# A change to a kernel

A Trainium2 kernel in raw Bass. Each change is traced through the code before it is run; then its result is given, and at the end why.

## The inputs

From the reference program:

~~~python
kernel_name = 'mk_prb_d1_jaxref_r8_b42707'
_drawn_inputs = setup_inputs
def setup_inputs(seed: int=0):
    np.random.seed(seed)
    _w = jnp.asarray
    def _L0_attn_setup():
        import jax, jax.numpy as jnp
        import numpy as np
        B, T, D, R = (4, 256, 128, 32)
        key = jax.random.key(seed)
        kx, ku = jax.random.split(key)
        x = jax.random.normal(kx, (B, T, D), dtype=jnp.float32)
        U = jax.random.normal(ku, (D, R), dtype=jnp.float32) * 0.05
        return {'x': x, 'U': U}
    _L0_attn_in = _L0_attn_setup()
    def _L0_ffn_setup():
        import jax, jax.numpy as jnp
        import numpy as np
        B, S, H = (4, 256, 128)
        E, K = (8, 2)
        I_R, I_S = (4 * H, 8 * H)
        CAP_FACTOR = 1.25
        SCALE = 1.0
        key = jax.random.key(seed)
        ks = jax.random.split(key, 9)
        std = 0.02
        return {'x': jax.random.normal(ks[0], (B, S, H), jnp.float32), 'router_w': std * jax.random.normal(ks[1], (E, H), jnp.float32), 'rg': std * jax.random.normal(ks[2], (E, H, I_R), jnp.float32), 'ru': std * jax.random.normal(ks[3], (E, H, I_R), jnp.float32), 'rd': std * jax.random.normal(ks[4], (E, I_R, H), jnp.float32), 'sg': std * jax.random.normal(ks[5], (H, I_S), jnp.float32), 'su': std * jax.random.normal(ks[6], (H, I_S), jnp.float32), 'sd': std * jax.random.normal(ks[7], (I_S, H), jnp.float32)}
    _L0_ffn_in = _L0_ffn_setup()
    _d = {'L0_attn_x': _L0_attn_in['x'], 'L0_attn_U': _L0_attn_in['U'], 'L0_ffn_router_w': _L0_ffn_in['router_w'], 'L0_ffn_rg': _L0_ffn_in['rg'], 'L0_ffn_ru': _L0_ffn_in['ru'], 'L0_ffn_rd': _L0_ffn_in['rd'], 'L0_ffn_sg': _L0_ffn_in['sg'], 'L0_ffn_su': _L0_ffn_in['su'], 'L0_ffn_sd': _L0_ffn_in['sd']}
    _x0 = _d['L0_attn_x']
    _d['L0_attn_x'] = jax.random.normal(jax.random.fold_in(jax.random.key(seed), 1), (4, 512, 128), dtype=_x0.dtype)
    del _x0
    return _d
def setup_inputs(seed=0):
    import zlib
    import numpy as np
    out = dict(_drawn_inputs(seed))
    spreads = {}
    factors = {'L0_attn_U': 8.0,
     'L0_ffn_router_w': 8.0,
     'L0_ffn_rg': 8.0,
     'L0_ffn_ru': 8.0,
     'L0_ffn_rd': 8.0,
     'L0_ffn_sg': 6.802,
     'L0_ffn_su': 6.762,
     'L0_ffn_sd': 6.765}
    for name, (base, spread) in spreads.items():
        noise = np.random.default_rng([zlib.crc32(name.encode()), seed]).standard_normal(out[name].shape)
        drawn = base * np.exp(spread * noise) if base else spread * noise
        out[name] = jnp.asarray(drawn.astype(out[name].dtype))
    for name, factor in factors.items():
        out[name] = (out[name] * factor).astype(out[name].dtype)
    return out
~~~

## The kernel

This version passes the check below. Parts that the changes do not touch are left out, as marked.

~~~python
from contextlib import ExitStack
import concourse.bass as bass
from concourse import mybir
ALU = mybir.AluOpType
ACT = mybir.ActivationFunctionType
AX_X = mybir.AxisListType.X
F32 = mybir.dt.float32
F32R = mybir.dt.float32r
BF16 = mybir.dt.bfloat16
I32 = mybir.dt.int32
P = 128
LN_EPS = 1e-5
RMS_EPS = 1.1920928955078125e-07
CAP_FACTOR = 1.25
TOP_K = 2
def moe_attention_kernel(nc, x_in, U_in, rw_in, rg_in, ru_in, rd_in, sg_in, su_in, sd_in, out):
    B, S, D = x_in.shape
    R = U_in.shape[1]
    E, _, IR = rg_in.shape
    IS = sg_in.shape[1]
    assert D == P and S == 512 and R == 32 and TOP_K == 2
    T = B * S
    NT = T // P
    TG = S // P
    CAP = max(int(CAP_FACTOR * T / E), 1)
    CR = IR // P
    CS = IS // P
    NO_SLOT = E * CAP
    TAIL = CAP - 2 * P
    assert 0 < TAIL <= P and E <= 8
    PASSES = [(0,), (1,), (2, 3)]
    pass_of = [i for i, gs in enumerate(PASSES) for _ in gs]
    assert len(pass_of) == B
    WARMING = 60
    EARLY = B - 1
    RW = D + 2
    XB = 5
    PARTS = 2
    WIDE = range(1, EARLY)
    NR = slice(3 * R, 3 * R + 4)
    def block_job(b):
        return b if b < EARLY else b + E
    def block_chunk(b):
        return CS * b if b < EARLY else CS * b + CR * E
    def expert_job(e):
        return EARLY + e
    def expert_chunk(e):
        return CS * EARLY + CR * e
    def wide_chunk(b, c):
        return CS * (b - WIDE[0]) + c
    def wide_of(q):
        w = q - block_chunk(WIDE[0])
        return w if 0 <= w < CS * len(WIDE) else None
    slots_dram = nc.dram_tensor("slots_dram", (E * CAP, RW), F32).ap()
    routed_dram = nc.dram_tensor("routed_dram", (2 * T, D), F32).ap()
    x_v = x_in.rearrange("b (t p) d -> b p t d", p=P)
    out_v = out.rearrange("b (t p) d -> b p t d", p=P)
    routed_v = routed_dram.rearrange("(k b t p) d -> k b p t d", k=2, b=B, p=P)
    with ExitStack() as ctx:
        def sb(name, shape, dt=F32):
            return ctx.enter_context(nc.sbuf_tensor(name, shape, dt))
        def sem(name):
            return ctx.enter_context(nc.semaphore(name))
        acc = sb("acc", [P, NT, D])
        row1 = sb("row1", [P, NT, RW + 1])
        row2 = sb("row2", [P, NT, RW])
        xn = row1[:, :, 2:RW]
        xn_ones = row1[:, :, 2:RW + 1]
        xnT_hi = sb("xnT_hi", [P, T], F32R)
        xnT_lo = sb("xnT_lo", [P, T], F32R)
        ident = sb("ident", [P, P])
        fill = sb("fill", [P, RW])
        minus_ones = sb("minus_ones", [P, P])
        tri = sb("tri", [P, P], BF16)
        ones_bf = sb("ones_bf", [P, P], BF16)
        ones_f = sb("ones_f", [P, P])
        e_ids = sb("e_ids", [P, E])
        e_ids_i = sb("e_ids_i", [P, E], I32)
        from_lo = sb("from_lo", [P, 1])
        minus_lo = sb("minus_lo", [P, 1])
        first_two = sb("first_two", [P, 1])
        last_two = sb("last_two", [P, 1])
        seg = sb("seg", [P, E * NT])
        slot0_i = sb("slot0_i", [P, E, NT], I32)
        slot0 = sb("slot0", [P, E, NT])
        slot_end = sb("slot_end", [P, E, NT])
        half = sb("half", [R, 4])
        rw_raw = sb("rw_raw", [E, D])
        rwT = sb("rwT", [P, 2 * B - 1, P // B], F32R)
        lgT = sb("lgT", [P, S])
        fold = sb("fold", [P, B, E])
        U_raw = sb("U_raw", [P, R])
        U_hi = sb("U_hi", [P, 3, R], F32R)
        U_lo = sb("U_lo", [P, 3, R], F32R)
        yL = sb("yL", [P, T], F32R)
        yR = sb("yR", [P, T], F32R)
        ysq = sb("ysq", [R, T])
        norm_parts = sb("norm_parts", [P, S], F32R)
        rden = sb("rden", [P, NT])
        stats = sb("stats", [P, NT, 6])
        mv = sb("mv", [P, NT, 2])
        ve = sb("ve", [P, 2, NT])
        root = sb("root", [P, 2, NT])
        nw_a = sb("nw_a", [P, 2, NT])
        nw_b = sb("nw_b", [P, 2, NT])
        nw_c = sb("nw_c", [P, 2, NT])
        rstd = sb("rstd", [P, 2, NT])
        nmr = sb("nmr", [P, NT])
        std = sb("std", [P, NT])
        rms = sb("rms", [P, NT])
        z = sb("z", [P, NT, E])
        z2 = sb("z2", [P, NT, E])
        key = sb("key", [P, NT, E])
        chosen = sb("chosen", [P, 2, NT, E])
        sel = sb("sel", [P, E, NT], BF16)
        m1 = sb("m1", [P, NT])
        m2 = sb("m2", [P, NT])
        i1 = sb("i1", [P, NT])
        i2 = sb("i2", [P, NT])
        e2 = sb("e2", [P, NT])
        e2p = sb("e2p", [P, NT])
        incl = sb("incl", [P, E, NT])
        pos = sb("pos", [P, E, NT])
        over = sb("over", [P, E, NT])
        slot = sb("slot", [P, E, NT])
        pick = sb("pick", [P, 2, NT, E])
        slot_f = sb("slot_f", [P, 2, NT])
        slot_i = sb("slot_i", [P, 2, NT], I32)
        sw_raw = sb("sw_raw", [P, 2, IS])
        sw_hi = sb("sw_hi", [P, 2, IS], F32R)
        sw_lo = sb("sw_lo", [P, 2, IS], F32R)
        sd = sb("sd", [P, CS, D])
        ew_raw = sb("ew_raw", [P, 2, 2, IR])
        ew_hi = sb("ew_hi", [P, 2, 2, IR], F32R)
        ew_lo = sb("ew_lo", [P, 2, 2, IR], F32R)
        rd = sb("rd", [P, 3, CR, D])
        xg = sb("xg", [P, XB, 3, RW])
        xgT_hi = sb("xgT_hi", [P, 2, CAP], F32R)
        xgT_lo = sb("xgT_lo", [P, 2, CAP], F32R)
        silu = sb("silu", [P, 2, S])
        hid_s = sb("hid_s", [P, 2, CS, S])
# ... lines 142 to 144 left out
        assert PARTS * S + CS * D <= T
        hid_hi, hid_lo = [t[:, 0:PARTS * S].rearrange("p (w i) -> p w i", w=PARTS) for t in (yL, yR)]
        sd_hi, sd_lo = [t[:, PARTS * S:PARTS * S + CS * D].rearrange("p (c d) -> p c d", c=CS)
                        for t in (yL, yR)]
        turned_out = sb("turned_out", [P, S])
        eo = sb("eo", [P, 2, 3, D])
        routed = [row1[:, :, 2:RW], row2[:, :, 2:RW]]
        bank = [ctx.enter_context(nc.psum_tensor(f"bank{i}", [P, 512], F32)) for i in range(8)]
        gate_b = [bank[0], bank[2]]
        up_b = [bank[1], bank[3]]
        down_b = [bank[4], bank[5]]
        turn_b = [bank[6], bank[7]]
        rw_ps = bank[4][:, 64:64 + E]
        assert 4 * E == P // B
        lg_ps = bank[5][:, 0:NT * E]
        rank_cols = slice(NT * 2 * E, NT * 3 * E)
        rank_ps = bank[5][:, rank_cols].rearrange("p (e t) -> p e t", e=E)
        tot_ps = bank[5][:, NT * 3 * E:NT * 4 * E]
        x_in_s = [sem(f"x_loaded{g}") for g in range(B)]
        rw_loaded, U_loaded = sem("rw_loaded"), sem("U_loaded")
        sw_loaded = [sem(f"sw_loaded{h}") for h in range(2)]
        sd_loaded = sem("sd_loaded")
        ew_loaded = [sem(f"ew_loaded{i}") for i in range(2)]
        rd_loaded = [sem(f"rd_loaded{i}") for i in range(3)]
        xg_loaded = [sem(f"xg_loaded{i}") for i in range(2)]
        slots_emptied = sem("slots_emptied")
        scattered = sem("scattered")
        eo_written = [sem(f"eo_written{i}") for i in range(2)]
        routed_loaded = [sem(f"routed_loaded{g}") for g in range(B)]
        row2_copied = sem("row2_copied")
        routed_zeroed = sem("routed_zeroed")
        out_written = sem("out_written")
        pool_step = sem("pool_step")
        consts = sem("consts")
        fill_set, fill_zeroed = sem("fill_set"), sem("fill_zeroed")
        ones_set = sem("ones_set")
        wgt_ready = sem("wgt_ready")
        dve_const = sem("dve_const")
        dve_step = sem("dve_step")
        ve_ready = sem("ve_ready")
        root_ready = sem("root_ready")
        rstd_ready, nmr_ready = sem("rstd_ready"), sem("nmr_ready")
        xn_ready = sem("xn_ready")
        xn_ready_act = sem("xn_ready_act")
        rwT_zeroed = sem("rwT_zeroed")
        rwT_turned, rwT_hi_s, rwT_ready = sem("rwT_turned"), sem("rwT_hi_s"), sem("rwT_ready")
        U_hi_s, U_ready = sem("U_hi_s"), sem("U_ready")
        xnT_turned, xnT_hi_s, xnT_ready = sem("xnT_turned"), sem("xnT_hi_s"), sem("xnT_ready")
        lgT_done, lgT_copied, lg_done = sem("lgT_done"), sem("lgT_copied"), sem("lg_done")
        y_done, y_hi_s, y_ready = sem("y_done"), sem("y_hi_s"), sem("y_ready")
        ysq_ready, n_done, nhi_ready = sem("ysq_ready"), sem("n_done"), sem("nhi_ready")
        norm_split, yL_ready = sem("norm_split"), sem("yL_ready")
        e2_asked, e2_ready = sem("e2_asked"), sem("e2_ready")
        sel_ready, rank_done = sem("sel_ready"), sem("rank_done")
        pos_ready = sem("pos_ready")
        slots_ready = sem("slots_ready")
        score_done, prob_ready = sem("score_done"), sem("prob_ready")
        att_done, att_added = sem("att_done"), sem("att_added")
        sw_hi_s, sw_ready = sem("sw_hi_s"), sem("sw_ready")
        ew_hi_s, ew_ready = sem("ew_hi_s"), sem("ew_ready")
        xg_turned, xg_hi_s, xg_ready = sem("xg_turned"), sem("xg_hi_s"), sem("xg_ready")
        chunk_done, silu_ready, hid_ready = sem("chunk_done"), sem("silu_ready"), sem("hid_ready")
        job_done = sem("job_done")
        sd_hi_s, sd_split = sem("sd_hi_s"), sem("sd_split")
        hid_hi_s, hid_split, parts_used = sem("hid_hi_s"), sem("hid_split"), sem("parts_used")
        out_copied = sem("out_copied")
        block_added, eo_ready = sem("block_added"), sem("eo_ready")
        summed = sem("summed")
        block = ctx.enter_context(nc.Block())
        @block.sync
        def _(sp):
            def load_expert_weights(e, s):
                sp.dma_start(ew_raw[:, s, 0, :], rg_in[e]).then_inc(ew_loaded[s], 16)
                sp.dma_start(ew_raw[:, s, 1, :], ru_in[e]).then_inc(ew_loaded[s], 16)
            def load_down(e, s):
                sp.dma_start(rd[:, s, :, :], rd_in[e].rearrange("(c p) d -> p c d", p=P)
                             ).then_inc(rd_loaded[s], 16)
            def load_slots(e, s):
                rows = slots_dram[e * CAP:(e + 1) * CAP, :]
                sp.dma_start(xg[:, e % XB, 0:2, :], rows[0:2 * P, :].rearrange("(p r) d -> p r d", r=2)
                             ).then_inc(xg_loaded[s], 16)
                sp.dma_start(xg[0:TAIL, e % XB, 2, :], rows[2 * P:CAP, :]).then_inc(xg_loaded[s], 16)
            def load_x(g):
                sp.dma_start(acc[:, TG * g:TG * g + TG, :], x_v[g]).then_inc(x_in_s[g], 16)
            def load_shared(h):
                cols = slice(IS // 2 * h, IS // 2 * (h + 1))
                sp.dma_start(sw_raw[:, 0, cols], sg_in[:, cols]).then_inc(sw_loaded[h], 16)
                sp.dma_start(sw_raw[:, 1, cols], su_in[:, cols]).then_inc(sw_loaded[h], 16)
            load_x(0)
            load_x(1)
            load_shared(0)
            for g in range(2, B):
                load_x(g)
            sp.dma_start(rw_raw[:, :], rw_in).then_inc(rw_loaded, 16)
            sp.dma_start(U_raw[:, :], U_in).then_inc(U_loaded, 16)
            load_shared(1)
# ... lines 241 to 284 left out
        def _(pool):
            steps = [0]
            def after(ins):
                steps[0] += 1
                ins.then_inc(pool_step, 1)
                pool.wait_ge(pool_step, steps[0])
            G = nc.gpsimd
# ... lines 292 to 316 left out
            for i in range(CS // 2):
                cols = slice(2 * P * i, 2 * P * (i + 1))
                pool.wait_ge(sw_hi_s, i + 1)
                G.tensor_tensor(sw_lo[:, :, cols], sw_raw[:, :, cols], sw_hi[:, :, cols].bitcast(F32),
                                ALU.subtract).then_inc(sw_ready, 1)
                if i == 1:
                    pool.wait_ge(U_hi_s, 1)
                    for j in range(3):
                        last = G.tensor_tensor(U_lo[:, j, :], U_raw[:, :], U_hi[:, j, :].bitcast(F32), ALU.subtract)
                    last.then_inc(U_ready, 1)
            pool.wait_ge(slots_emptied, 16)
# ... lines 328 to 332 left out
            for t in range(NT):
                for k, row in enumerate((row1, row2)):
                    G.indirect_dma_start(
                        slots_dram, bass.IndirectOffsetOnAxis(slot_i[:, k, t:t + 1], 0), row[:, t, 0:RW], None,
                        bounds_check=E * CAP - 1, oob_is_err=False).then_inc(scattered, 16)
            def split_weights(e):
                pool.wait_ge(ew_hi_s, 2 * (e + 1))
                G.tensor_tensor(ew_lo[:, e % 2, :, :], ew_raw[:, e % 2, :, :],
                                ew_hi[:, e % 2, :, :].bitcast(F32), ALU.subtract).then_inc(ew_ready, 1)
            def write_routed(e):
                pool.wait_ge(eo_ready, e + 1)
                for r in range(3):
                    n = P if r < 2 else TAIL
                    G.indirect_dma_start(
                        routed_dram, bass.IndirectOffsetOnAxis(xg[0:n, e % XB, r, 1:2].bitcast(I32), 0),
                        eo[0:n, e % 2, r, :], None,
                        bounds_check=2 * T - 1, oob_is_err=False).then_inc(eo_written[e % 2], 16)
            split_weights(0)
            split_weights(1)
            pool.wait_ge(routed_zeroed, 16)
            for e in range(1, E):
                if e + 1 < E:
                    split_weights(e + 1)
                write_routed(e - 1)
            write_routed(E - 1)
        @block.scalar
        def _(act):
            C = nc.scalar
            def root_of(gs):
                ts = slice(TG * gs[0], TG * (gs[-1] + 1))
                act.wait_ge(ve_ready, pass_of[gs[0]] + 1)
                C.activation(root[:, :, ts], ve[:, :, ts], ACT.Sqrt, scale=0.25).then_inc(root_ready, 1)
            def normalize(g):
                act.wait_ge(nmr_ready, pass_of[g] + 1)
                for t in range(TG * g + TG // 2, TG * g + TG):
                    last = C.activation(xn[:, t, :], acc[:, t, :], ACT.Identity, bias=nmr[:, t:t + 1],
                                        scale=rstd[:, 0, t:t + 1])
                last.then_inc(xn_ready_act, 1)
            def turned_hi(g):
                act.wait_ge(xnT_turned, g + 1)
                C.copy(xnT_hi[:, S * g:S * g + S], turn_b[g % 2][:, :]).then_inc(xnT_hi_s, 1)
            def y_hi(g):
                cols = slice(S * g, S * g + S)
                act.wait_ge(y_done, g + 1)
                C.copy(yL[0:3 * R, cols], turn_b[g % 2][0:3 * R, :])
                C.copy(yR[0:3 * R, cols], turn_b[g % 2][0:3 * R, :]).then_inc(y_hi_s, 1)
                C.activation(ysq[:, cols], turn_b[g % 2][0:R, :], ACT.Square).then_inc(ysq_ready, 1)
            def n_hi(g):
                act.wait_ge(n_done, g + 1)
                if g > 0:
                    act.wait_ge(y_ready, g)
                    act.wait_ge(yL_ready, g)
                C.copy(norm_parts[NR, :], turn_b[g % 2][NR, :]).then_inc(nhi_ready, 1)
            def n_left(g):
                act.wait_ge(norm_split, g + 1)
                C.activation(yL[NR, S * g:S * g + S], norm_parts[NR, :].bitcast(F32), ACT.Identity,
                             bias=first_two[NR, 0:1], scale=last_two[NR, 0:1]).then_inc(yL_ready, 1)
            def exps(b):
                for j in range(TG):
                    t = TG * b + j
                    act.wait_ge(score_done, t + 1)
                    if j == 0 and b >= 2:
                        act.wait_ge(att_done, 2 * (b - 1))
                    C.activation(probs[:, b % 2, j, :], bank[j][:, :], ACT.Exp, scale=2.0
                                 ).then_inc(prob_ready, 1)
            def silu_chunk(q, n):
                act.wait_ge(chunk_done, q + 1)
                if q >= 2 and wide_of(q - 2) is not None:
                    act.wait_ge(hid_split, wide_of(q - 2) + 1)
                elif q >= 2:
                    act.wait_ge(hid_ready, q - 1)
                C.activation(silu[:, q % 2, 0:n], gate_b[q % 2][:, 0:n], ACT.Silu).then_inc(silu_ready, 1)
            def split_hi(w):
                q = block_chunk(WIDE[0]) + w
                act.wait_ge(hid_ready, q + 1)
                if w >= PARTS:
                    act.wait_ge(parts_used, w - PARTS + 1)
                C.copy(hid_hi[:, w % PARTS, :], silu[:, q % 2, :]).then_inc(hid_hi_s, 1)
            def copy_out(b):
                act.wait_ge(parts_used, wide_chunk(b, CS - 1) + 1)
                if b > WIDE[0]:
                    act.wait_ge(job_done, block_job(b - 1) + 1)
                C.copy(turned_out[:, :], down_b[block_job(b) % 2][:, :]).then_inc(out_copied, 1)
            def round_weights(e, w):
                if w == 0:
                    act.wait_ge(ew_loaded[e % 2], 32 * (e // 2 + 1))
                    if e >= 2:
                        act.wait_ge(chunk_done, expert_chunk(e - 1))
                C.copy(ew_hi[:, e % 2, w, :], ew_raw[:, e % 2, w, :]).then_inc(ew_hi_s, 1)
            def slots_hi(e):
                act.wait_ge(xg_turned, e + 1)
                if e >= 2:
                    act.wait_ge(chunk_done, expert_chunk(e - 1))
                C.copy(xgT_hi[:, e % 2, :], turn_b[e % 2][:, 0:CAP]).then_inc(xg_hi_s, 1)
            def expert_out(e):
                act.wait_ge(job_done, expert_job(e) + 1)
                if e >= 2:
                    act.wait_ge(eo_written[e % 2], 48 * (e // 2))
                for r in range(3):
                    n = P if r < 2 else TAIL
                    last = C.activation(eo[0:n, e % 2, r, :], down_b[expert_job(e) % 2][0:n, D * r:D * r + D],
                                        ACT.Copy, scale=xg[0:n, e % XB, r, 0:1])
                last.then_inc(eo_ready, 1)
            def round_shared(i):
                cols = slice(2 * P * i, 2 * P * (i + 1))
                act.wait_ge(sw_loaded[2 * i * P // (IS // 2)], 32)
                C.copy(sw_hi[:, :, cols], sw_raw[:, :, cols]).then_inc(sw_hi_s, 1)
            root_of(PASSES[0])
            round_shared(0)
# ... lines 442 to 492 left out
            C.copy(sd_hi, sd[:, :, :]).then_inc(sd_hi_s, 1)
            for b in WIDE:
                for c in range(CS):
                    w = wide_chunk(b, c)
                    if w >= 1:
                        split_hi(w - 1)
                    silu_chunk(block_chunk(b) + c, S)
                    if c == 1 and b > WIDE[0]:
                        copy_out(b - 1)
                    if b == EARLY - 1:
                        if 3 <= c < 5:
                            round_weights(1, c - 3)
                        elif 5 <= c < 7:
                            slots_hi(c - 5)
            split_hi(wide_chunk(EARLY - 1, CS - 1))
            for e in range(E):
                for c in range(CR):
                    silu_chunk(expert_chunk(e) + c, CAP)
                    if e == 0 and c == 1:
                        copy_out(EARLY - 1)
                    if c == 1 and 1 <= e < E - 1:
                        slots_hi(e + 1)
                        round_weights(e + 1, 0)
                        round_weights(e + 1, 1)
                    if c == 1 and e >= 1:
                        expert_out(e - 1)
            for c in range(CS):
                silu_chunk(block_chunk(B - 1) + c, S)
                if c == 1:
                    expert_out(E - 1)
        @block.vector
        def _(dve):
            steps = [0]
            V = nc.vector
            def mark(ins):
                steps[0] += 1
                ins.then_inc(dve_step, 1)
            def settle():
                dve.wait_ge(dve_step, steps[0])
            def then(ins):
                mark(ins)
                settle()
            V.memset(fill[:, 0:1], 0.0)
            V.memset(fill[:, 2:RW], 0.0).then_inc(fill_zeroed, 1)
            V.memset(half[:, :], -0.5)
            V.memset(rwT[:, :, :].bitcast(F32), 0.0).then_inc(rwT_zeroed, 1)
            V.memset(ones_bf[:, :], 1.0).then_inc(ones_set, 1)
            V.memset(row1[:, :, RW:RW + 1], 1.0)
            def stats_of(g):
                dve.wait_ge(x_in_s[g], 16)
                for t in range(TG * g, TG * g + TG):
                    last = V.bn_stats(stats[:, t, :], acc[:, t, :])
                mark(last)
            def variances_of(gs):
                settle()
                ts = slice(TG * gs[0], TG * (gs[-1] + 1))
                for t in range(ts.start, ts.stop):
                    last = V.bn_aggr(mv[:, t, :], stats[:, t, :])
                then(last)
                V.tensor_scalar(ve[:, 0, ts], mv[:, ts, 1], LN_EPS, None, ALU.add)
                V.tensor_scalar(ve[:, 1, ts], mv[:, ts, 1], 1.0 + RMS_EPS, LN_EPS * RMS_EPS, ALU.mult, ALU.add
                                ).then_inc(ve_ready, 1)
            def rstd_of(gs):
                ts = slice(TG * gs[0], TG * (gs[-1] + 1))
                n = pass_of[gs[0]] + 1
                dve.wait_ge(root_ready, n)
                then(V.reciprocal(nw_a[:, :, ts], root[:, :, ts]))
                then(V.tensor_tensor(nw_b[:, :, ts], nw_a[:, :, ts], ve[:, :, ts], ALU.mult))
                then(V.scalar_tensor_tensor(out=nw_c[:, :, ts], in0=nw_b[:, :, ts], scalar=0.25,
                                            in1=root[:, :, ts], op0=ALU.mult, op1=ALU.add))
                V.reciprocal(rstd[:, :, ts], nw_c[:, :, ts]).then_inc(rstd_ready, 1)
                dve.wait_ge(rstd_ready, n)
                V.scalar_tensor_tensor(out=nmr[:, ts], in0=mv[:, ts, 0], scalar=-1.0, in1=rstd[:, 0, ts],
                                       op0=ALU.mult, op1=ALU.mult).then_inc(nmr_ready, 1)
            def normalize(g):
                for t in range(TG * g, TG * g + TG // 2):
                    last = V.tensor_scalar(xn[:, t, :], acc[:, t, :], mv[:, t, 0:1], rstd[:, 0, t:t + 1],
                                           ALU.subtract, ALU.mult)
                last.then_inc(xn_ready, 1)
            def turned_lo(g):
                cols = slice(S * g, S * g + S)
                dve.wait_ge(xnT_hi_s, g + 1)
                V.tensor_tensor(xnT_lo[:, cols], turn_b[g % 2][:, :], xnT_hi[:, cols].bitcast(F32),
                                ALU.subtract).then_inc(xnT_ready, 1)
            def per_token(ap):
                return ap.rearrange("p (t o) -> p t o", o=1).to_broadcast([P, NT, E])
            ids = e_ids[:, :].rearrange("p (o e) -> p o e", o=1).to_broadcast([P, NT, E])
            def route_logits():
                dve.wait_ge(lg_done, 1)
                then(V.tensor_tensor(z[:, :, :].rearrange("p (g j) e -> p j g e", g=B),
                                     lg_ps.rearrange("p (j g e) -> p j g e", j=TG, g=B),
                                     rms[:, :].rearrange("p (g j o) -> p j g o", g=B, o=1
                                                         ).to_broadcast([P, TG, B, E]), ALU.mult))
                mark(V.tensor_reduce(m1[:, :], z[:, :, :], AX_X, ALU.max))
            def route_best():
                settle()
                then(V.tensor_tensor(z2[:, :, :], z[:, :, :], per_token(m1[:, :]), ALU.subtract))
                then(V.tensor_scalar(z[:, :, :], z2[:, :, :], -87.5, None, ALU.max))
                mark(V.tensor_scalar(z2[:, :, :], z[:, :, :], 0.0, float(E), ALU.is_lt, ALU.mult))
            def route_first():
                settle()
                then(V.tensor_tensor(key[:, :, :], z2[:, :, :], ids, ALU.add))
                then(V.tensor_reduce(i1[:, :], key[:, :, :], AX_X, ALU.min))
                mark(V.tensor_tensor(chosen[:, 0, :, :], ids, per_token(i1[:, :]), ALU.is_equal))
            def route_next():
                settle()
                then(V.scalar_tensor_tensor(out=z2[:, :, :], in0=chosen[:, 0, :, :], scalar=-1000.0, in1=z[:, :, :],
                                            op0=ALU.mult, op1=ALU.add))
                V.tensor_reduce(m2[:, :], z2[:, :, :], AX_X, ALU.max).then_inc(e2_asked, 1)
                dve.wait_ge(e2_asked, 1)
                mark(V.tensor_tensor(key[:, :, :], z2[:, :, :], per_token(m2[:, :]), ALU.is_lt))
            def route_second():
                settle()
                then(V.scalar_tensor_tensor(out=z2[:, :, :], in0=key[:, :, :], scalar=float(E), in1=ids,
                                            op0=ALU.mult, op1=ALU.add))
                mark(V.tensor_reduce(i2[:, :], z2[:, :, :], AX_X, ALU.min))
            def route_chosen():
                settle()
                then(V.tensor_tensor(chosen[:, 1, :, :], ids, per_token(i2[:, :]), ALU.is_equal))
                V.tensor_tensor(sel[:, :, :].rearrange("p e t -> p t e"), chosen[:, 0, :, :], chosen[:, 1, :, :], ALU.add
                                ).then_inc(sel_ready, 1)
            def route_slots():
                flat = lambda a: a.rearrange("p e t -> p (e t)")
                dve.wait_ge(rank_done, 1)
                then(V.tensor_tensor_scan(flat(incl[:, :, :]), seg[:, :], tot_ps, 0.0, ALU.mult, ALU.add))
                V.tensor_tensor(pos[:, :, :], incl[:, :, :], rank_ps, ALU.add).then_inc(pos_ready, 1)
                dve.wait_ge(pos_ready, 1)
                then(V.tensor_tensor(over[:, :, :], pos[:, :, :], slot_end[:, :, :], ALU.is_ge))
                then(V.scalar_tensor_tensor(out=flat(slot[:, :, :]), in0=flat(over[:, :, :]),
                                            scalar=float(2 * NO_SLOT), in1=flat(pos[:, :, :]),
                                            op0=ALU.mult, op1=ALU.add))
                for k in range(2):
                    last = V.tensor_tensor(pick[:, k, :, :], chosen[:, k, :, :],
                                           slot[:, :, :].rearrange("p e t -> p t e"), ALU.mult)
                then(last)
                then(V.tensor_reduce(slot_f[:, :, :], pick[:, :, :, :], AX_X, ALU.add))
                V.tensor_scalar(slot_i[:, :, :], slot_f[:, :, :], float(NO_SLOT), None, ALU.min
                                ).then_inc(slots_ready, 1)
            def route_weights():
                dve.wait_ge(e2_ready, 1)
                then(V.tensor_scalar(e2p[:, :], e2[:, :], 1.0, None, ALU.add))
                then(V.reciprocal(row1[:, :, 0], e2p[:, :]))
                V.tensor_tensor(row2[:, :, 0], row1[:, :, 0], e2[:, :], ALU.mult).then_inc(wgt_ready, 1)
            def y_lo(g):
                cols = slice(S * g, S * g + S)
                ps = turn_b[g % 2]
                dve.wait_ge(y_hi_s, g + 1)
                V.tensor_tensor(yR[R:2 * R, cols], ps[R:2 * R, :], yL[R:2 * R, cols].bitcast(F32),
                                ALU.subtract)
                V.tensor_tensor(yL[2 * R:3 * R, cols], ps[2 * R:3 * R, :],
                                yR[2 * R:3 * R, cols].bitcast(F32), ALU.subtract)
            def n_lo(g):
                dve.wait_ge(nhi_ready, g + 1)
                V.scalar_tensor_tensor(out=norm_parts[NR, :], in0=norm_parts[NR, :].bitcast(F32),
                                       scalar=minus_lo[NR, 0:1], in1=turn_b[g % 2][NR, :],
                                       op0=ALU.mult, op1=ALU.add).then_inc(norm_split, 1)
                dve.wait_ge(norm_split, g + 1)
                V.tensor_scalar(yR[NR, S * g:S * g + S], norm_parts[NR, :].bitcast(F32),
                                first_two[NR, 0:1], last_two[NR, 0:1], ALU.mult, ALU.add).then_inc(y_ready, 1)
            def add_attention(b, h):
                dve.wait_ge(att_done, 2 * b + h + 1)
                o = down_b[h][:, 0:2 * (D + 1)].rearrange("p (r c) -> p r c", r=2)
                t = TG * b + 2 * h
                then(V.reciprocal(rden[:, t:t + 2], o[:, :, D]))
                for r in range(2):
                    last = V.scalar_tensor_tensor(out=acc[:, t + r, :], in0=o[:, r, 0:D],
                                                  scalar=rden[:, t + r:t + r + 1], in1=acc[:, t + r, :],
                                                  op0=ALU.mult, op1=ALU.add)
                last.then_inc(att_added, 1)
            def mult_chunk(q, n, hid):
                dve.wait_ge(silu_ready, q + 1)
                V.tensor_tensor(hid, up_b[q % 2][:, 0:n], silu[:, q % 2, 0:n], ALU.mult).then_inc(hid_ready, 1)
            def split_lo(w):
                q = block_chunk(WIDE[0]) + w
                dve.wait_ge(hid_hi_s, w + 1)
                V.tensor_tensor(hid_lo[:, w % PARTS, :], silu[:, q % 2, :],
                                hid_hi[:, w % PARTS, :].bitcast(F32), ALU.subtract).then_inc(hid_split, 1)
            def slots_lo(e):
                dve.wait_ge(xg_hi_s, e + 1)
                V.tensor_tensor(xgT_lo[:, e % 2, :], turn_b[e % 2][:, 0:CAP],
                                xgT_hi[:, e % 2, :].bitcast(F32), ALU.subtract).then_inc(xg_ready, 1)
            def block_sum(b):
                dve.wait_ge(job_done, block_job(b) + 1)
                if b > 0:
                    dve.wait_ge(att_added, 2 * (b + 1))
                a = acc[:, TG * b:TG * b + TG, :].rearrange("p t d -> p (t d)")
                source = turn_b[1] if b in WIDE else down_b[block_job(b) % 2]
                V.tensor_tensor(a, source[:, :], a, ALU.add).then_inc(block_added, 1)
            def last_block_sum(h):
                job = block_job(B - 1)
                dve.wait_ge(job_done, job + 1 + h)
                t = TG * (B - 1) + 2 * h
                a = acc[:, t:t + 2, :].rearrange("p t d -> p (t d)")
                V.tensor_tensor(a, down_b[(job + h) % 2][:, 0:2 * D], a, ALU.add).then_inc(block_added, 1)
            def mult_of_block(b, c):
                if b == B - 1 and c == 0:
                    dve.wait_ge(att_added, 2 * B)
                mult_chunk(block_chunk(b) + c, S, hid_s[:, b % 2, c, :])
            def add_routed(g):
                if g < B - 1:
                    dve.wait_ge(block_added, g + 1)
                dve.wait_ge(routed_loaded[g], 32)
                ts = slice(TG * g, TG * g + TG)
                then(V.tensor_tensor(acc[:, ts, :], routed[0][:, ts, :], acc[:, ts, :], ALU.add))
                V.tensor_tensor(acc[:, ts, :], routed[1][:, ts, :], acc[:, ts, :], ALU.add
                                ).then_inc(summed, 1)
# ... lines 699 to 709 left out
            dve.wait_ge(rwT_hi_s, 1)
            V.tensor_tensor(rwT[:, B - 1, E:2 * E], rw_ps, rwT[:, B - 1, 0:E].bitcast(F32), ALU.subtract
                            ).then_inc(rwT_ready, 1)
            variances_of(PASSES[2])
# ... lines 714 to 759 left out
            for b in range(1, B):
                add_attention(b, 0)
                add_attention(b, 1)
                if b == B - 2:
                    dve.wait_ge(sd_hi_s, 1)
                    V.tensor_tensor(sd_lo, sd[:, :, :], sd_hi.bitcast(F32), ALU.subtract).then_inc(sd_split, 1)
            for b in WIDE:
                for c in range(CS):
# ... lines 768 to 791 left out
            last_block_sum(0)
            last_block_sum(1)
        @block.tensor
        def _(pe):
            M = nc.tensor.matmul
            def parts(o, w_hi, w_lo, m_hi, m_lo):
                M(o, w_hi, m_hi, start=True, stop=False)
                M(o, w_hi, m_lo, start=False, stop=False)
                return M(o, w_lo, m_hi, start=False, stop=True)
            def warm(n):
                with pe.Fori(0, n, 5):
                    for _ in range(5):
                        M(turn_b[1][:, 0:P], ones_bf[:, :], ones_bf[:, :], start=True, stop=True)
            def turn(g):
                pe.wait_ge(xn_ready, g + 1)
                pe.wait_ge(xn_ready_act, g + 1)
                if g >= 2:
                    pe.wait_ge(xnT_ready, g - 1)
                for j in range(TG):
                    last = nc.tensor.transpose(turn_b[g % 2][:, P * j:P * j + P], xn[:, TG * g + j, :],
                                               ident[:, :])
                last.then_inc(xnT_turned, 1)
            def logits(g):
                pe.wait_ge(xnT_ready, g + 1)
                cols = slice(S * g, S * g + S)
                w = rwT[:, B - 1 - g:2 * B - 1 - g, :].rearrange("p b c -> p (b c)")
                M(bank[4][:, :], w, xnT_hi[:, cols], start=(g == 0), stop=False)
                M(bank[4][:, :], w, xnT_lo[:, cols], start=False, stop=(g == B - 1)).then_inc(lgT_done, 1)
            def fold_logits():
                pe.wait_ge(lgT_copied, 1)
                for j in range(TG):
                    last = M(lg_ps[:, B * E * j:B * E * (j + 1)], lgT[:, P * j:P * j + P],
                             fold[:, :, :].rearrange("p g e -> p (g e)"), start=True, stop=True)
                last.then_inc(lg_done, 1)
            def project(g):
                cols = slice(S * g, S * g + S)
                if g < 2:
                    pe.wait_ge(xnT_ready, B + g - 1)
                else:
                    pe.wait_ge(y_ready, g - 1)
                parts(turn_b[g % 2][0:3 * R, :], U_hi[:, :, :].rearrange("p j r -> p (j r)"),
                      U_lo[:, :, :].rearrange("p j r -> p (j r)"), xnT_hi[:, cols], xnT_lo[:, cols]
                      ).then_inc(y_done, 1)
            def norms(g):
                pe.wait_ge(ysq_ready, g + 1)
                M(turn_b[g % 2][NR, :], half[:, :], ysq[:, S * g:S * g + S], start=True, stop=True
                  ).then_inc(n_done, 1)
            def scores(b):
                pe.wait_ge(y_ready, b + 1)
                pe.wait_ge(yL_ready, b + 1)
                for j in range(TG):
                    if b == 0:
                        pe.wait_ge(hid_ready, CS - 1 + j // 2)
                    else:
                        pe.wait_ge(prob_ready, TG * (b - 1) + j + 1)
                    M(bank[j][:, :], yL[0:3 * R + 4, S * b + P * j:S * b + P * j + P],
                      yR[0:3 * R + 4, S * b:S * b + S], start=True, stop=True).then_inc(score_done, 1)
            def attend(b, h):
                pe.wait_ge(prob_ready, TG * (b + 1))
                if b >= 1:
                    pe.wait_ge(att_added, 2 * (b - 1) + h + 1)
                elif h == 0:
                    pe.wait_ge(block_added, 1)
                else:
                    pe.wait_ge(pos_ready, 1)
                for i in range(2 * h, 2 * h + 2):
                    for j in range(TG):
                        last = M(down_b[h][:, (D + 1) * (i % 2):(D + 1) * (i % 2 + 1)],
                                 probs[:, b % 2, j, P * i:P * i + P], xn_ones[:, TG * b + j, :],
                                 start=(j == 0), stop=(j == TG - 1))
                last.then_inc(att_done, 1)
            def ranks():
                pe.wait_ge(sel_ready, 1)
                s = sel[:, :, :].rearrange("p e t -> p (e t)")
                M(bank[5][:, rank_cols], tri[:, :], s, start=True, stop=False)
                M(bank[5][:, rank_cols], ones_f[0:1, :], slot0[0:1, :, :].rearrange("p e t -> p (e t)"),
                  start=False, stop=True)
                M(tot_ps, ones_bf[:, :], s, start=True, stop=True).then_inc(rank_done, 1)
            def up_chunk(q, n, w_hi, w_lo, m_hi, m_lo):
                if q >= 2:
                    pe.wait_ge(silu_ready, q - 1)
                parts(gate_b[q % 2][:, 0:n], w_hi(0), w_lo(0), m_hi, m_lo)
                if q >= 2:
                    pe.wait_ge(hid_ready, q - 1)
                parts(up_b[q % 2][:, 0:n], w_hi(1), w_lo(1), m_hi, m_lo).then_inc(chunk_done, 1)
            def up_block(b, cs=range(CS)):
                pe.wait_ge(xnT_ready, b + 1)
                for c in cs:
                    if b == 0:
                        pe.wait_ge(sw_ready, c // 2 + 1)
                    up_chunk(block_chunk(b) + c, S, lambda w: sw_hi[:, w, P * c:P * c + P],
                             lambda w: sw_lo[:, w, P * c:P * c + P],
                             xnT_hi[:, S * b:S * b + S], xnT_lo[:, S * b:S * b + S])
            def bank_free(job):
                if job == 0:
                    pe.wait_ge(lgT_copied, 1)
                elif job <= 2:
                    pe.wait_ge(att_added, 2 * B)
                elif job - 2 < EARLY:
                    pe.wait_ge(block_added, job - 1)
                else:
                    pe.wait_ge(eo_ready, job - 1 - EARLY)
            def down_tile(o, b, i, cs=range(CS)):
                for c in cs:
                    last = M(o, hid_s[:, b % 2, c, P * i:P * i + P], sd[:, c, :],
                             start=(c == 0), stop=(c == CS - 1))
                return last
            def down_block(b, tiles=range(TG)):
                job = block_job(b)
                if 0 in tiles:
                    bank_free(job)
                    if b == 0:
                        pe.wait_ge(sd_loaded, 16)
                    pe.wait_ge(hid_ready, block_chunk(b) + CS)
                for i in tiles:
                    last = down_tile(down_b[job % 2][:, D * i:D * i + D], b, i)
                if TG - 1 in tiles:
                    last.then_inc(job_done, 1)
# ... lines 910 to 922 left out
            def down_wide(w):
                b, c = WIDE[0] + w // CS, w % CS
                o = down_b[block_job(b) % 2][:, :]
                if w == 0:
                    pe.wait_ge(sd_split, 1)
                if c == 0:
                    bank_free(block_job(b))
                pe.wait_ge(hid_split, w + 1)
                M(o, sd_hi[:, c, :], hid_hi[:, w % PARTS, :], start=(c == 0), stop=False)
                M(o, sd_hi[:, c, :], hid_lo[:, w % PARTS, :], start=False, stop=False)
                M(o, sd_lo[:, c, :], hid_hi[:, w % PARTS, :], start=False, stop=(c == CS - 1)
                  ).then_inc(parts_used, 1)
            def turn_out(b):
                pe.wait_ge(out_copied, b - WIDE[0] + 1)
                if b == WIDE[0]:
                    pe.wait_ge(y_ready, B)
                else:
                    pe.wait_ge(xg_ready, 2)
                for i in range(TG):
                    last = nc.tensor.transpose(turn_b[1][:, P * i:P * i + P],
                                               turned_out[:, P * i:P * i + P], ident[:, :])
                last.then_inc(job_done, 1)
            def turn_slots(e):
# ... lines 946 to 953 left out
                for r in range(3):
                    n = P if r < 2 else TAIL
                    last = nc.tensor.transpose(turn_b[s][:, P * r:P * r + n], xg[0:n, e % XB, r, 2:RW],
                                               ident[0:n, 0:n])
                last.then_inc(xg_turned, 1)
            def up_expert(e, cs=range(CR)):
                s = e % 2
                pe.wait_ge(ew_ready, e + 1)
                pe.wait_ge(xg_ready, e + 1)
                for c in cs:
                    up_chunk(expert_chunk(e) + c, CAP, lambda w: ew_hi[:, s, w, P * c:P * c + P],
                             lambda w: ew_lo[:, s, w, P * c:P * c + P], xgT_hi[:, s, :], xgT_lo[:, s, :])
            def down_expert(e):
                job = expert_job(e)
                bank_free(job)
                pe.wait_ge(rd_loaded[e % 3], 16 * (e // 3 + 1))
                pe.wait_ge(hid_ready, expert_chunk(e) + CR)
                for r in range(3):
                    n = P if r < 2 else TAIL
                    for c in range(CR):
                        last = M(down_b[job % 2][0:n, D * r:D * r + D], hid_e[:, e % 2, c, P * r:P * r + n],
                                 rd[:, e % 3, c, :], start=(c == 0), stop=(c == CR - 1))
                last.then_inc(job_done, 1)
# ... lines 977 to 1043 left out
_INS = ['L0_attn_x', 'L0_attn_U', 'L0_ffn_router_w', 'L0_ffn_rg', 'L0_ffn_ru', 'L0_ffn_rd',
        'L0_ffn_sg', 'L0_ffn_su', 'L0_ffn_sd']
_OUTS = [((4, 512, 128), 'float32')]
def kernel(**inputs):
# ... lines 1048 to 1053 left out
    for name in _INS:
        a = _np.ascontiguousarray(inputs[name])
        arrays[f"in_{name}_dram"] = a
        args.append(nc.dram_tensor(f"in_{name}_dram", a.shape, _mybir.dt.from_np(a.dtype), kind="ExternalInput").ap())
    for i, (shape, dtype) in enumerate(_OUTS):
        dt = _mybir.dt.from_np(_np.dtype(dtype))
        args.append(nc.dram_tensor(f"out_{i}_dram", shape, dt, kind="ExternalOutput").ap())
# ... lines 1061 to 1065 left out
~~~

## The check

Each version is built for the chip and then run in the instruction-level simulator with its race detector on. The run must end, and the outputs must be finite and agree with the reference within bounds. A version can fail by a data race, a semaphore race, a deadlock, NaN or inf, wrong values, a read of memory that it has not written, or a refusal by the build. The simulator fills memory that was never written with NaN and refuses most reads of bytes that still belong to an earlier tile.

## Change 1, to the kernel above

~~~diff
--- before.py
+++ after.py
@@ -84,7 +84,7 @@
         slot0_i = sb("slot0_i", [P, E, NT], I32)
         slot0 = sb("slot0", [P, E, NT])
         slot_end = sb("slot_end", [P, E, NT])
-        half = sb("half", [R, 4])
+        minus_half = sb("minus_half", [2 * R, P], F32R)
         rw_raw = sb("rw_raw", [E, D])
         rwT = sb("rwT", [P, 2 * B - 1, P // B], F32R)
         lgT = sb("lgT", [P, S])
@@ -94,7 +94,8 @@
         U_lo = sb("U_lo", [P, 3, R], F32R)
         yL = sb("yL", [P, T], F32R)
         yR = sb("yR", [P, T], F32R)
-        ysq = sb("ysq", [R, T])
+        ysq = sb("ysq", [2 * R, 2, S])
+        ysq_parts = sb("ysq_parts", [2 * R, 2, S], F32R)
         norm_parts = sb("norm_parts", [P, S], F32R)
         rden = sb("rden", [P, NT])
         stats = sb("stats", [P, NT, 6])
@@ -193,6 +194,7 @@
         lgT_done, lgT_copied, lg_done = sem("lgT_done"), sem("lgT_copied"), sem("lg_done")
         y_done, y_hi_s, y_ready = sem("y_done"), sem("y_hi_s"), sem("y_ready")
         ysq_ready, n_done, nhi_ready = sem("ysq_ready"), sem("n_done"), sem("nhi_ready")
+        halves_set, ysq_split, y_parts_ready = sem("halves_set"), sem("ysq_split"), sem("y_parts_ready")
         norm_split, yL_ready = sem("norm_split"), sem("yL_ready")
         e2_asked, e2_ready = sem("e2_asked"), sem("e2_ready")
         sel_ready, rank_done = sem("sel_ready"), sem("rank_done")
@@ -374,9 +376,12 @@
             def y_hi(g):
                 cols = slice(S * g, S * g + S)
                 act.wait_ge(y_done, g + 1)
+                if g >= 2:
+                    act.wait_ge(n_done, g - 1)
+                C.activation(ysq_parts[:, g % 2, :], turn_b[g % 2][0:2 * R, :], ACT.Square)
+                C.activation(ysq[R:2 * R, g % 2, :], turn_b[g % 2][R:2 * R, :], ACT.Square).then_inc(ysq_ready, 1)
                 C.copy(yL[0:3 * R, cols], turn_b[g % 2][0:3 * R, :])
                 C.copy(yR[0:3 * R, cols], turn_b[g % 2][0:3 * R, :]).then_inc(y_hi_s, 1)
-                C.activation(ysq[:, cols], turn_b[g % 2][0:R, :], ACT.Square).then_inc(ysq_ready, 1)
             def n_hi(g):
                 act.wait_ge(n_done, g + 1)
                 if g > 0:
@@ -534,7 +539,9 @@
                 settle()
             V.memset(fill[:, 0:1], 0.0)
             V.memset(fill[:, 2:RW], 0.0).then_inc(fill_zeroed, 1)
-            V.memset(half[:, :], -0.5)
+            V.memset(minus_half[:, :].bitcast(F32), 0.0).then_inc(halves_set, 1)
+            dve.wait_ge(halves_set, 1)
+            V.memset(minus_half[:, NR].bitcast(F32), -0.5).then_inc(halves_set, 1)
             V.memset(rwT[:, :, :].bitcast(F32), 0.0).then_inc(rwT_zeroed, 1)
             V.memset(ones_bf[:, :], 1.0).then_inc(ones_set, 1)
             V.memset(row1[:, :, RW:RW + 1], 1.0)
@@ -636,11 +643,14 @@
             def y_lo(g):
                 cols = slice(S * g, S * g + S)
                 ps = turn_b[g % 2]
+                dve.wait_ge(ysq_ready, g + 1)
+                V.tensor_tensor(ysq_parts[R:2 * R, g % 2, :], ysq[R:2 * R, g % 2, :],
+                                ysq_parts[R:2 * R, g % 2, :].bitcast(F32), ALU.subtract).then_inc(ysq_split, 1)
                 dve.wait_ge(y_hi_s, g + 1)
                 V.tensor_tensor(yR[R:2 * R, cols], ps[R:2 * R, :], yL[R:2 * R, cols].bitcast(F32),
                                 ALU.subtract)
                 V.tensor_tensor(yL[2 * R:3 * R, cols], ps[2 * R:3 * R, :],
-                                yR[2 * R:3 * R, cols].bitcast(F32), ALU.subtract)
+                                yR[2 * R:3 * R, cols].bitcast(F32), ALU.subtract).then_inc(y_parts_ready, 1)
             def n_lo(g):
                 dve.wait_ge(nhi_ready, g + 1)
                 V.scalar_tensor_tensor(out=norm_parts[NR, :], in0=norm_parts[NR, :].bitcast(F32),
@@ -833,8 +843,11 @@
                       U_lo[:, :, :].rearrange("p j r -> p (j r)"), xnT_hi[:, cols], xnT_lo[:, cols]
                       ).then_inc(y_done, 1)
             def norms(g):
-                pe.wait_ge(ysq_ready, g + 1)
-                M(turn_b[g % 2][NR, :], half[:, :], ysq[:, S * g:S * g + S], start=True, stop=True
+                if g == 0:
+                    pe.wait_ge(halves_set, 2)
+                pe.wait_ge(y_parts_ready, g + 1)
+                pe.wait_ge(ysq_split, g + 1)
+                M(turn_b[g % 2][:, :], minus_half[:, :], ysq_parts[:, g % 2, :], start=True, stop=True
                   ).then_inc(n_done, 1)
             def scores(b):
                 pe.wait_ge(y_ready, b + 1)
~~~

### Trace

1. The hunks in order.
 - `half` [32, 4] F32 becomes `minus_half` [64, 128] F32R.
 - `ysq` [32, 2048] becomes [64, 2, 512], and `ysq_parts` [64, 2, 512] F32R is new.
 - New semaphores: `halves_set`, `ysq_split`, `y_parts_ready`.
 - `y_hi`: a wait on `n_done` for g >= 2, then two Squares ahead of the copies. `ysq_ready` now sits on the second Square.
 - DVE start: two memsets of `minus_half`.
 - `y_lo`: a subtract into `ysq_parts`, and an increment on its last instruction.
 - `norms`: new waits, and a matmul over all 128 partitions of `turn_b[g % 2]`.

2. Space. `ysq` took 8192 bytes per partition. Now `ysq` takes 4096 and `ysq_parts` 4096, so the sum is unchanged. `half` at 16 bytes becomes 512, so growth is 496 bytes. The printed tensors of the old version add up as follows:
 - through `row2` 24896, both xnT 41280, the small constants through `slot_end` 45976, through `U_lo` 50472;
 - yL/yR 66856, `ysq` 75048, routing state 85160, `sw_*` 109736, `sd` 113832, `ew_*` 138408;
 - `rd` 144552, `xg` 152352, xgT 157472, `silu` 161568, `hid_s` 194336, `eo` and `turned_out` 199456.
 The allocations of `probs` and `hid_e` are not printed. If `hid_e` is [P, 2, 4, 320] F32 (10240 bytes) and the only hidden allocation, the sum is 209696 against about 212,800, leaving about 3,100. The added 496 fits in that case. The total cannot be formed beyond this.

3. Values. Does the new matmul give -0.5 times the sum of y squared? `project` multiplies by `U_hi` and `U_lo` flattened to 96 columns. `U_lo` takes `U_raw` minus `U_hi[:, j]` for each of three j, so rows 0:32, 32:64 and 64:96 of the bank should hold three copies of y (the write of `U_hi` is not printed). `ysq_parts[0:64]` gets the rounded y squared. `ysq[32:64]` gets the F32 square. The DVE then sets `ysq_parts[32:64]` to the square minus its rounded form. The contraction over 64 rows is hi + lo, each weighted by -0.5, which replaces 32 full squares at -0.5. Columns 96:100 of `minus_half` hold -0.5, so output partitions 96..99 get the sum and the rest get zero. `n_hi` and `n_lo` read exactly `NR`, 96:100. The value stands, with lo rounding far below the hi rounding.

4. Shapes and legality. lhsT is [64, 128], rhs is [64, 512], and the output is [128, 512] F32 in one 2 KiB bank. Both operands are F32R at start partition 0. -0.5 and 0 are exact in any rounded form, and the F32 bitcast memset has the same form as the one for `rwT`. The ACT Square reads PSUM partitions 0:64 or 32:64 and writes SBUF at the same partitions. The new DVE subtract has both SBUF inputs at partition 32, so they share a quadrant and the Trainium skill's "VectorE: DVE Perf Modes" warning about inputs in different quadrants does not apply. `start=True` clears bits in all four quadrants. Is another group open in that bank? `project(g)` ended with `stop=True` and is fully consumed at this point (step 6), so none is.

5. `minus_half` initialisation. The first memset covers 64 x 128 and increments to 1. `dve.wait_ge(halves_set, 1)` orders the overlapping second write, which increments to 2. PE waits for 2 at g = 0, and later norms follow on the same queue. No increment is ambiguous. Nothing printed still names `half`.

6. The matmul now overwrites y itself in partitions 0..95. Could a reader of y still be running? The readers are two Squares and two copies on ACT, and two subtracts on DVE. `y_lo` waits `y_hi_s >= g + 1`, which is attached to ACT's last copy. The Squares precede it in ACT's strict FIFO. `y_parts_ready` rides on the second DVE subtract, behind the yR subtract in the same FIFO. `norms(g)` waits `y_parts_ready >= g + 1`, so all six reads precede the write. An ACT/DVE bank conflict with the matmul is excluded by the same chain. The new DVE subtract, which can overlap ACT's copies, touches only SBUF. The old overlap of Square and `y_lo` on the bank is gone.

7. `ysq_parts` within one trip. ACT writes all 64 rows and then `ysq`, whose instruction carries `ysq_ready`. DVE waits `ysq_ready >= g + 1` and updates rows 32:64 in place with equal addressing. PE waits `ysq_split >= g + 1`. Rows 0:32 come from ACT and are covered through the same DVE wait. Rows 0:32 of `ysq` are never written, but nobody reads them. This access needs no more.

8. Slot reuse over trips.
 - g = 0 and 1 take slots 0 and 1 with no wait, at first use.
 - g = 2 rewrites slot 0 after `n_done >= 1`. `norms(0)` has then read slot 0, and it had waited `ysq_split >= 1`, so DVE's read of `ysq` slot 0 is also done.
 - g = 3 waits `n_done >= 2`, the same for slot 1.
 The counts match.

9. Can the `n_done` wait deadlock ACT? `y_hi(2)` first waits `y_done >= 3`, and `project(2)` waits `y_ready >= 1`. That comes from `n_lo(0)`, behind `nhi_ready` 1, behind `n_done` 1. The new wait is therefore already met. The same holds for g = 3 with `n_done` 2.

10. The new edge from `y_lo(g)` on DVE to `norms(g)` on PE. `y_lo(g)` needs only `y_hi(g)`, which needs `project(g)`. `n_hi(1)` waits `y_ready >= 1` and `yL_ready >= 1` as before. A cycle would need DVE to wait, ahead of `y_lo(g)`, on something PE issues after `norms(g)` or ACT issues after `n_hi(g)`, for example a `mult_chunk`. The call order on all three engines is in left-out lines, so this stays open. Nothing printed forms a cycle.

11. After the matmul, is the bank reused safely? `project(g + 2)` waits `y_ready >= g + 1`, set by the second op of `n_lo(g)`, whose first op read `turn_b` and was waited for by `norm_split`. `n_hi(g)` was read before that through `nhi_ready`. The first `turn_out` waits `y_ready >= B`. Part of `turn_slots` is left out; the bank is held no longer than before, since `n_lo(g)` is still its last reader.

12. yL/yR for `scores`. `y_ready` still follows both `y_lo` writes on the DVE queue, and partitions 96:100 of yL are ordered by `yL_ready`. The new `y_parts_ready` has one waiter with monotone counts. `ysq_ready`, formerly PE's wait, is now waited on only by DVE, and PE reaches it through `ysq_split`.

13. Weighing. The values, first use, slot reuse and semaphores close. The riskiest new access is the full-bank write in `norms`, closed by `pe.wait_ge(y_parts_ready, g + 1)` together with `dve.wait_ge(y_hi_s, g + 1)`. What remains is an unseen call order that could form a cycle. The forecast is a pass.

Verdict before the run: it passes the check (chance of passing: 86 in 100).

### Result

The version passed the check. It also gave the right result on a Trainium2 chip.

## Why change 1 passed

A near version failed with a data race:

~~~text
PsumBankConflict: PSUM bank conflict (core 0): DVE READ(bank6) and the earlier Activation READ(bank6) both use PSUM bank 6, partitions 32-63, and nothing orders them: the earlier instruction is Activation instruction #32 and engine DVE is only synchronized with Activation instructions through #30.
Prior Instruction I-440 : ACT Activation out=[dt.float32@ysq_set+32768:[[1024, 32], [1, 512]]] in=[dt.float32@bank6_set+16384:[[512, 32], [1, 512]], 0, 1, 0] func=ActivationFunctionType.Square  update:S[ysq_ready]++1
[cut]
~~~

From that version to this one:

~~~diff
--- before.py
+++ after.py
@@ -377,10 +377,10 @@
                 cols = slice(S * g, S * g + S)
                 act.wait_ge(y_done, g + 1)
-                C.copy(yL[0:3 * R, cols], turn_b[g % 2][0:3 * R, :])
-                C.copy(yR[0:3 * R, cols], turn_b[g % 2][0:3 * R, :]).then_inc(y_hi_s, 1)
                 if g >= 2:
                     act.wait_ge(n_done, g - 1)
                 C.activation(ysq_parts[:, g % 2, :], turn_b[g % 2][0:2 * R, :], ACT.Square)
                 C.activation(ysq[R:2 * R, g % 2, :], turn_b[g % 2][R:2 * R, :], ACT.Square).then_inc(ysq_ready, 1)
+                C.copy(yL[0:3 * R, cols], turn_b[g % 2][0:3 * R, :])
+                C.copy(yR[0:3 * R, cols], turn_b[g % 2][0:3 * R, :]).then_inc(y_hi_s, 1)
             def n_hi(g):
                 act.wait_ge(n_done, g + 1)
@@ -644,4 +644,7 @@
                 cols = slice(S * g, S * g + S)
                 ps = turn_b[g % 2]
+                dve.wait_ge(ysq_ready, g + 1)
+                V.tensor_tensor(ysq_parts[R:2 * R, g % 2, :], ysq[R:2 * R, g % 2, :],
+                                ysq_parts[R:2 * R, g % 2, :].bitcast(F32), ALU.subtract).then_inc(ysq_split, 1)
                 dve.wait_ge(y_hi_s, g + 1)
                 V.tensor_tensor(yR[R:2 * R, cols], ps[R:2 * R, :], yL[R:2 * R, cols].bitcast(F32),
@@ -649,7 +652,4 @@
                 V.tensor_tensor(yL[2 * R:3 * R, cols], ps[2 * R:3 * R, :],
                                 yR[2 * R:3 * R, cols].bitcast(F32), ALU.subtract).then_inc(y_parts_ready, 1)
-                dve.wait_ge(ysq_ready, g + 1)
-                V.tensor_tensor(ysq_parts[R:2 * R, g % 2, :], ysq[R:2 * R, g % 2, :],
-                                ysq_parts[R:2 * R, g % 2, :].bitcast(F32), ALU.subtract).then_inc(ysq_split, 1)
             def n_lo(g):
                 dve.wait_ge(nhi_ready, g + 1)
~~~

The weakest place is `turn_b[g % 2]` partitions 32-63, which ACT's two Squares and DVE's `y_lo` subtract into `yR` all read.

The near version issued the copies, with `y_hi_s`, before the Squares. DVE waited only `y_hi_s` before reading. The message names ACT instruction #32, the Square updating `ysq_ready`, as the earlier read, with DVE synchronized only through #30, likely the second copy. The DVE read is likely `ps[R:2 * R, :]`. The first Square read the same quadrant equally unordered.

Here the Squares precede the copy that carries `y_hi_s`, and ACT is strict FIFO. `dve.wait_ge(y_hi_s, g + 1)` therefore covers all four ACT reads. The earlier `dve.wait_ge(ysq_ready, g + 1)` covers both Squares as well; either move alone would likely suffice (not run).

The rule comes from the message and from the PSUM page: two engines may not access one bank × 32-partition quadrant together, reads included. The original kernel also left its Square after `y_hi_s`, but it read only `[0:R]`, quadrant 0, while `y_lo` read partitions 32-95.

Against the new full-bank matmul, `y_parts_ready` on the last subtract keeps `norms` behind every read.

The trace in hindsight. The forecast was right. Step 6 decided it: it counts six reads, puts the Squares before the copy carrying `y_hi_s`, and chains the matmul behind them. It says the "old overlap of Square and `y_lo` on the bank is gone" without noting that this overlap lay in different quadrants. The sums in step 2 recount: 199456, 209696, about 3,100 left, growth 496. Step 2 guessed at `hid_e` and at no other hidden allocation, step 3 rested on the unprinted `U_hi` write, step 10 on unprinted call order, and step 11 partly on `turn_slots`. The pass settles the space, value and deadlock doubts for this version.

To carry over. When an ACT read of PSUM is widened into a quadrant that DVE reads afterwards, check that the semaphore DVE waits on rides on that read, on a later ACT compute instruction, on a later ACT drain or an ACT instruction behind it, or on an instruction of an engine that had waited for one of these, even though both accesses are reads.
